# A change to a kernel

A Trainium2 kernel in raw Bass. Each change is traced through the code before it is run; then its result is given, and at the end why.

## The inputs

From the reference program:

~~~python
kernel_name = 'mk_hybrid_d1_jaxref_r4_e9aa7d'
~~~

The reference program's inputs, by name, type and shape:

~~~text
L0_attn_a_x: float32 [8, 512, 256]
L0_attn_a_w_qkv: float32 [256, 3072]
L0_attn_a_w_conv: float32 [16, 1, 13, 1]
L0_attn_a_w_fc: float32 [1024, 256]
L0_attn_a_b_fc: float32 [256]
L0_attn_b_Wq: float32 [256, 256]
L0_attn_b_Wk: float32 [256, 256]
L0_attn_b_Wv: float32 [256, 256]
L0_attn_b_Wo: float32 [256, 256]
L0_ffn_v_first: float32 [4, 512, 256]
L0_ffn_capital_shares: float32 [3]
L0_ffn_ln1_w: float32 [256]
L0_ffn_ln1_b: float32 [256]
L0_ffn_ln2_w: float32 [256]
L0_ffn_ln2_b: float32 [256]
L0_ffn_Wr: float32 [256, 256]
L0_ffn_Wv: float32 [256, 256]
L0_ffn_Wo: float32 [256, 256]
L0_ffn_Ws: float32 [256, 256]
L0_ffn_K_rwkv: float32 [2, 256, 1024]
L0_ffn_V_rwkv: float32 [2, 1024, 256]
L0_ffn_conf_rwkv: float32 [2, 256]
L0_ffn_W1: float32 [256, 256]
L0_ffn_W2: float32 [256, 256]
L0_ffn_W3: float32 [256, 256]
L0_ffn_conf_trans: float32 [256]
L0_ffn_w_diff: float32 [256]
L0_ffn_W_aff: float32 [256, 3]
L0_ffn_W_bridge: float32 [256, 256]
~~~

## The kernel

This version passes the check below. Parts that the changes do not touch are left out, as marked.

~~~python
from contextlib import ExitStack
import concourse.bass as bass
import numpy as np
from concourse import mybir
from concourse.alu_op_type import AluOpType as ALU
F32 = mybir.dt.float32
F32R = mybir.dt.float32r
BF16 = mybir.dt.bfloat16
ACT = mybir.ActivationFunctionType
AX_X = mybir.AxisListType.X
MAX_ALL = bass.bass_isa.ReduceOp.max
P = 128
B, T, C = 8, 512, 256
TT = T // P
CT = C // P
# ... lines 16 to 35 left out
        self.data = [ctx.enter_context(nc.psum_tensor(f"bank{b}", [P, T], F32)) for b in range(8)]
# ... lines 37 to 39 left out
class Fills:
    def __init__(self, banks, order, rounds=1):
        self.banks = banks
        self.before = list(banks.used)
# ... lines 44 to 46 left out
            self.place[name] = (b, self.each[b])
            self.each[b] += 1
        banks.used = [u + n * rounds for u, n in zip(banks.used, self.each)]
    def data(self, *name):
        return self.banks.data[self.place[name][0]]
    def filled(self, *name):
        return self.banks.bank_full[self.place[name][0]]
    def released(self, *name):
        return self.banks.bank_free[self.place[name][0]]
    def full(self, it, *name):
        b, k = self.place[name]
        return self.banks.bank_full[b], self.before[b] + it * self.each[b] + k + 1
    def read(self, it, *name):
        b, k = self.place[name]
        return self.banks.bank_free[b], self.before[b] + it * self.each[b] + k + 2
    def free(self, it, *name):
        b, k = self.place[name]
        return self.banks.bank_free[b], self.before[b] + it * self.each[b] + k + 1
class Signals:
    def __init__(self, nc):
        self.nc, self.stack, self.numbers = nc, ExitStack(), []
    def sem(self, name):
        handle = self.stack.enter_context(self.nc.semaphore(name))
        self.numbers.append(handle.num)
        return handle
class Core:
    def __init__(self, nc, ctx):
        self.nc = nc
        self.banks = Banks(nc, ctx)
        self.x = ctx.enter_context(nc.sbuf_tensor("x_tokens", [P, B * XB], F32))
        self.ident = ctx.enter_context(nc.sbuf_tensor("ident", [P, P], F32))
        self.neg_half = ctx.enter_context(nc.sbuf_tensor("neg_half", [P, TT], F32))
        self.setup_done = ctx.enter_context(nc.semaphore("setup_done"))
        self.ident_loaded = ctx.enter_context(nc.semaphore("ident_loaded"))
        self.last, self.signals = None, Signals(nc)
    def next_stage(self):
        if self.last is not None:
            self.last.stack.close()
        self.last, self.signals = self.signals, Signals(self.nc)
    def clear_last(self, eng):
        numbers = sorted(self.last.numbers)
        starts = [n for n in numbers if n - 1 not in numbers]
# ... lines 89 to 94 stand in the diff
BATCHES_H = B // HALVES
LANDMARKS_H = BATCHES_H * M
PROJ = NP
GP = NP // 2
GROUPS = NP // GP
def landmarks(core, la, dram):
    nc, banks, x = core.nc, core.banks, core.x
    with ExitStack() as ctx:
        sem = core.signals.sem
        buf = lambda name, shape: sbuf(nc, ctx, name, shape)
        wqk, pool16 = buf("wqk", [P, CT, 2 * INNER]), buf("lm_pool", [P, P // LG])
        stats, mv = buf("lm_stats", [P, B, TT, 6]), buf("lm_mv", [P, B, TT, 2])
        var, rstd, nm, nmr = (buf(n, [P, B, TT]) for n in ("lm_var", "lm_rstd", "lm_nm", "lm_nmr"))
        ring = [buf(f"lm_xn{n}", [P, TT, C]) for n in range(2)]
        xsum = buf("lm_xsum", [P, CT, B * M])
        neg_max, row_sum, row_rcp = (buf(n, [P, B, NP]) for n in ("lm_neg_max", "lm_row_sum", "lm_row_rcp"))
        ql, kl = (buf(n, [P, NP, B * M]) for n in ("ql", "kl"))
        a, aT = buf("a", [P, B, NP, M]), buf("aT", [P, BATCHES_H, NP, M])
        wv_raw = la.v[:].rearrange("p t n -> p (t n)")
        later = wv_raw.rearrange("p (b j m) -> p b j m", b=BATCHES_H, m=M)
        spare = [a[:, b:b + 2].rearrange("p b j m -> p (b j m)").rearrange("p (t c) -> p t c", c=C) for b in (BATCHES_H, BATCHES_H + 2)]
        xn_of = lambda b: (la.xn, ring[0], ring[1], ring[0], spare[0], spare[1], ring[1], ring[0])[b]
        aT_of = lambda b: aT[:, b] if b < BATCHES_H else later[:, b - BATCHES_H]
        names = ("stats_done", "mv_done", "norm_steps", "xn_done", "max_done", "exp_done", "sum_done", "rcp_done", "a_done", "rows_summed",
                 "columns_summed", "zeroed", "eyes_done", "wv_hi", "wv_lo", "centred")
        s = {n: sem("lm_" + n) for n in names}
        x_loaded = [sem(f"x_loaded{b}") for b in range(B)]
        w_loaded, consts_loaded, wv_loaded = sem("wqk_loaded"), sem("lm_consts_loaded"), sem("wv_loaded")
        stored, stored_first = sem("landmarks_stored"), sem("landmarks_stored_first")
        NORM_STEPS, CONSTS, ZEROED, EYES = 4, 32, 4, 3
        work = [("pool", b) for b in range(BATCHES_H)] + [("proj", 0, i) for i in range(PROJ)]
        work += [("sim", 0), ("pool", 4), ("pool", 5), ("sim", 1), ("pool", 6), ("pool", 7), ("sim", 2), ("sim", 3)]
        for i in range(PROJ):
            work += [("proj", 1, i)] + ([("aT", i // 2)] if i in (1, 3, 5) else [])
        work += [("sim", 4), ("sim", 5), ("aT", 3), ("sim", 6), ("aT", 4), ("sim", 7), ("aT", 5), ("aT", 6), ("aT", 7)]
        homes, used = {"pool": (0, 1), "proj": (2, 3, 4), "sim": (5, 6), "aT": (7,)}, {}
        order = []
        for name in work:
            n = used[name[0]] = used.get(name[0], -1) + 1
            order.append((name, homes[name[0]][n % len(homes[name[0]])]))
        fl = Fills(banks, order)
        full, free, read = (lambda *n: fl.full(0, *n)), (lambda *n: fl.free(0, *n)), (lambda *n: fl.read(0, *n))
        grid = lambda ap: ap[:].rearrange("p (j m) -> p j m", m=M)
        spread = lambda ap: ap.unsqueeze(2).to_broadcast([P, NP, M])
        with nc.Block() as block:
            @block.sync
            def _(sp):
                for bank_free in banks.bank_free:
                    sp.sem_inc(bank_free, 1)
        with nc.Block() as block:
            @block.sync
            def _(sp):
# ... lines 147 to 172 left out
                sp.dma_start(core.ident[:], dram["ident"]).then_inc(core.ident_loaded, 16)
# ... lines 174 to 186 left out
                sp.wait_ge(core.ident_loaded, 16)
            @block.scalar
            def _(act):
                def centre(b):
                    act.wait_ge(s["norm_steps"], (b + 1) * NORM_STEPS)
                    if b in (3, 6, 7):
                        act.wait_ge(*full("pool", {3: 1, 6: 2, 7: 3}[b]))
                    for t in range(TT):
                        nc.scalar.activation(xn_of(b)[:, t, :], cols(x, b * XB + t * C, C), ACT.Identity, bias=nmr[:, b, t:t + 1],
                                             scale=rstd[:, b, t:t + 1]).then_inc(s["xn_done"], 1)
# ... lines 197 to 247 left out
            def _(pool):
# ... lines 249 to 253 left out
                def deviation(b):
                    pool.wait_ge(s["mv_done"], (b + 1) * TT)
                    g.tensor_scalar(var[:, b], mv[:, b, :, 1], EPS, None, ALU.add).then_inc(s["norm_steps"], 1)
                    pool.wait_ge(s["norm_steps"], b * NORM_STEPS + 1)
                    g.tensor_tensor(rstd[:, b], var[:, b], core.neg_half[:], ALU.pow).then_inc(s["norm_steps"], 1)
                    pool.wait_ge(s["norm_steps"], b * NORM_STEPS + 2)
                    g.tensor_tensor(nm[:, b], mv[:, b, :, 0], rstd[:, b], ALU.mult).then_inc(s["norm_steps"], 1)
                    pool.wait_ge(s["norm_steps"], b * NORM_STEPS + 3)
                    g.tensor_scalar(nmr[:, b], nm[:, b], -1.0, None, ALU.mult).then_inc(s["norm_steps"], 1)
# ... lines 263 to 277 left out
            def _(dve):
                v = nc.vector
                for b in range(B):
# ... lines 281 to 283 left out
                    for t in range(TT):
                        dve.wait_ge(s["stats_done"], b * TT + t + 1)
                        v.bn_aggr(mv[:, b, t, :], stats[:, b, t, :]).then_inc(s["mv_done"], 1)
# ... lines 287 to 320 left out
            def _(pe):
                def pool(b):
                    pe.wait_ge(s["xn_done"], (b + 1) * TT)
# ... lines 324 to 425 left out
def layer_a(core, la, dram):
    nc, banks, x = core.nc, core.banks, core.x
    HH = NP // 2
    PASSES = ((0, 0), (0, 1), (1, 0))
    with ExitStack() as ctx:
# ... lines 431 to 435 left out
        split = lambda name, shape: [sbuf(nc, ctx, f"{name}_{part}", shape, F32R) for part in ("hi", "lo")]
# ... lines 437 to 448 left out
        names = ("stats_done", "mv_done", "var_done", "rstd_done", "xn_done", "max1_done", "exp1_done", "sum1_done", "rcp1_done",
                 "probs1_done", "max3_done", "rcp3_done", "bias_added", "hi_done", "t1_done")
# ... lines 451 to 469 left out
        fills = Fills(banks, [(n, i % 4) for i, n in enumerate(order)] + [(("av3", 0), 4), (("av3", 1), 5), (("y", 0), 4), (("y", 1), 5)], B)
        inverse_order = [((*n, g), 6 + g) for n in INVERSE_STEPS for g in range(GROUPS)]
        inverse_fills = Fills(banks, inverse_order, B)
# ... lines 473 to 489 left out
        with nc.Block() as block:
            @block.sync
            def _(sp):
# ... lines 493 to 502 left out
            def _(dve):
                def statistics(n):
                    dve.wait_ge(s["xn_done"], n * TT)
                    for t in range(TT):
                        nc.vector.bn_stats(stats[:, t, :], cols(x, n * XB + t * C, C)).then_inc(s["stats_done"], 1)
                    for t in range(TT):
                        dve.wait_ge(s["stats_done"], n * TT + t + 1)
                        nc.vector.bn_aggr(mv[:, t, :], stats[:, t, :]).then_inc(s["mv_done"], 1)
                def normalise(n):
                    dve.wait_ge(s["rstd_done"], n + 1)
                    for t in range(TT):
                        nc.vector.tensor_scalar(xn[:, t, :], cols(x, n * XB + t * C, C), mv[:, t, 0:1], rstd[:, t:t + 1],
                                                ALU.subtract, ALU.mult).then_inc(s["xn_done"], 1)
                def second_part(it, *name):
                    hi, lo = parts_of[name]
                    dve.wait_ge(s["hi_done"], it * len(parts_of) + part_at[name] + 1)
# ... lines 519 to 629 left out
                dve.sem_inc(s["mv_done"], TT)
                dve.sem_inc(s["xn_done"], TT)
                rounds(batch, step)
            @block.gpsimd
            def _(pool):
                def inverse_deviation(n):
                    pool.wait_ge(s["mv_done"], (n + 1) * TT)
                    nc.gpsimd.tensor_scalar(rstd[:], mv[:, :, 1], EPS, None, ALU.add).then_inc(s["var_done"], 1)
                    pool.wait_ge(s["var_done"], n + 1)
                    nc.gpsimd.tensor_tensor(rstd[:], rstd[:], core.neg_half[:], ALU.pow).then_inc(s["rstd_done"], 1)
                def batch(it, last, mark):
                    if not last:
                        inverse_deviation(it + 1)
                    pool.wait_ge(s["xn_done"], it * TT + TT)
# ... lines 644 to 655 left out
                pool.sem_inc(s["rstd_done"], 1)
                rounds(batch, lambda fl, it, i: None)
            @block.scalar
            def _(act):
# ... lines 660 to 662 left out
                def first_part(it, *name):
                    act.wait_ge(*fills.full(it, *name))
                    nc.scalar.activation(parts_of[name][0], fills.data(*name)[:], ACT.Copy).then_inc(s["hi_done"], 1)
# ... lines 666 to 741 left out
            def _(pe):
# ... lines 743 to 745 left out
                def begin(it, *name):
                    return begin_in(fills, it, *name)
                steps = [(k, a, b) for k in range(CT) for a, b in PASSES]
                def from_xn(it, name, t, weight):
                    data = begin(it, *name)
# ... lines 751 to 767 left out
                def scores3(it, j):
                    data = begin(it, "s3", j)
# ... lines 770 to 772 left out
                def turn3(it, j):
                    pe.wait_ge(*fills.read(it, "s3", j))
                    data = begin(it, "e3T", j)
                    for t in range(TT):
                        last = nc.tensor.transpose(data[:, t * P:(t + 1) * P], e3[:, j % 2, t * P:(t + 1) * P], core.ident[:])
                    last.then_inc(fills.filled("e3T", j), 1)
                def values3(it, j):
                    half, jj = j // HH, j % HH
                    if jj == 0:
                        for t in range(TT):
                            pe.wait_ge(*fills.read(it, "v", half, t))
                        begin(it, "av3", half)
# ... lines 785 to 828 left out
                def convolve(it, j):
                    data = begin(it, "c", j)
# ... lines 831 to 839 left out
                def batch(it, last, mark):
                    if it:
                        mark(0)
                    pe.wait_ge(s["xn_done"], it * TT + TT)
                    for k in range(CT):
                        data = begin(it, "xT", k)
                        for t in range(TT):
                            last = nc.tensor.transpose(data[:, t * P:(t + 1) * P], xn[:, t, k * P:(k + 1) * P], core.ident[:])
                        last.then_inc(fills.filled("xT", k), 1)
                    pe.wait_ge(s["landmarks_loaded"], it * 64 + 64)
                    for name, weight, diag in (("u", la.wqT, kl_diag), ("g", la.wkT, ql_diag)):
                        for k in range(4):
                            data = begin(it, name, k)
# ... lines 853 to 886 left out
                    data = begin(it, "avT")
# ... lines 888 to 893 left out
                    for k in range(4):
                        data = begin(it, "fc", k)
# ... lines 896 to 900 left out
                    for j in range(1, NP + 1):
                        if 2 <= j < NP - 1:
                            convolve(it, j + 1)
                        if j == 1:
                            for k in range(4):
                                pe.wait_ge(*fills.read(it, "fc", k))
                            for k in range(2):
                                begin(it, "y", k)
# ... lines 909 to 944 left out
class FeedForward:
    def __init__(self, nc, ctx, run):
        self.run = run
        split = lambda name, shape: [sbuf(nc, ctx, f"{name}_{part}_{run}", shape, F32R) for part in ("hi", "lo")]
        self.kbuf = [sbuf(nc, ctx, f"k_rwkv{b}_{run}", [P, KW], F32R) for b in range(2)]
        self.k_bias = [sbuf(nc, ctx, f"k_bias{b}_{run}", [P, HT]) for b in range(2)]
# ... lines 951 to 962 left out
def router(core, ff, moe, ctx, dram, x_out):
    nc, banks, x = core.nc, core.banks, core.x
    run, prepares = ff.run, ff.run == 0
    buf = lambda name, shape, dtype=F32: sbuf(nc, ctx, f"{name}_{run}", shape, dtype)
    split = lambda name, shape: [buf(f"{name}_{part}", shape, F32R) for part in ("hi", "lo")]
    sem = lambda name: core.signals.sem(f"{name}_{run}")
# ... lines 969 to 984 left out
    top, either, wc, wc_eps, rcp = (buf(n, [P, TT]) for n in ("f_top", "f_either", "f_wc", "f_wc_eps", "f_rcp"))
# ... lines 986 to 998 left out
    names = ("stats_done", "mv_done", "norm_steps", "xn_done", "xq_done", "xT_hi", "gate_done", "gate2_done", "g_hi", "g_lo", "x1_added",
             "stats2_done", "mv2_done", "norm2_steps", "hq_done", "hT_hi", "t_hi", "t_lo", "route_steps", "sig_done", "x_steps",
             "position_done", "counted", "consts_done", "empty_done", "offsets_done", "flags_done", "w_hi_done", "w_lo_done", "biased", "k_ready", "last_t_lo")
# ... lines 1002 to 1020 left out
    for n, (name, _, _) in enumerate(parts):
# ... lines 1022 to 1042 left out
    for j in range(B + 1):
# ... lines 1044 to 1051 left out
        elif j == B:
            order += [("route", m), ("u", m, 0), ("routeT", m), ("u", m, 1), ("rank", m)] + pair("w3", m)
# ... lines 1054 to 1058 left out
        order += pair("w3", m) + [("rank", m)] if 0 < j < B else []
# ... lines 1060 to 1062 left out
    fl = Fills(banks, [(name, n % 8) for n, name in enumerate(order)])
    full, free, read = (lambda *n: fl.full(0, *n)), (lambda *n: fl.free(0, *n)), (lambda *n: fl.read(0, *n))
    with nc.Block() as block:
        @block.sync
        def _(sp):
# ... lines 1068 to 1156 left out
        def _(dve):
            def ready(*waits):
                for wait in waits:
                    dve.wait_ge(*wait)
# ... lines 1161 to 1163 left out
            def statistics(n):
                if n:
                    ready((s["mv_done"], n * TT))
                if n >= 2:
                    ready((s["xq_done"], (n - 1) * TT), (s["xn_done"], (n - 1) * TT), (s["norm_steps"], (n - 1) * NORM_STEPS))
                for t in range(TT):
                    nc.vector.bn_stats(stats[:, t, :], cols(x, n * XB + t * C, C)).then_inc(s["stats_done"], 1)
                for t in range(TT):
                    ready((s["stats_done"], n * TT + t + 1))
                    nc.vector.bn_aggr(mv[:, n % 2, t, :], stats[:, t, :]).then_inc(s["mv_done"], 1)
            def normalise(n):
                ready((s["norm_steps"], (n + 1) * NORM_STEPS))
                if n:
                    ready(full("xT", n - 1, CT - 1))
                for t in range(TT):
                    nc.vector.tensor_scalar(xq[:, t, :], cols(x, n * XB + t * C, C), mv[:, n % 2, t, 0:1], both[:, n % 2, t:t + 1],
                                            ALU.subtract, ALU.mult).then_inc(s["xq_done"], 1)
# ... lines 1181 to 1195 left out
            def route(n):
# ... lines 1197 to 1221 left out
                v.tensor_tensor(row[:, :, COEF_COL], coef[:, :, 0], coef[:, :, 1], ALU.add).then_inc(s["position_done"], 1)
                v.tensor_scalar(row[:, :, ID_COL], ids[:], float(n * T), None, ALU.add).then_inc(s["position_done"], 1)
                v.tensor_scalar(left[:], ids[:], -1.0, float(LAST - n * T), ALU.mult, ALU.add).then_inc(s["position_done"], 1)
                ready((s["position_done"], n * 5 + 3), (s["counted"], n * 3 + 1))
                v.scalar_tensor_tensor(out=down_by[:], in0=up[:], scalar=1.0, in1=left[:], op0=ALU.subtract, op1=ALU.mult).then_inc(
                    s["position_done"], 1)
            def place(n):
                ready(full("rank", n), (s["position_done"], n * 5 + 4))
                nc.vector.tensor_tensor(position[:, n], fl.data("rank", n)[:, 0:TT], down_by[:], ALU.subtract).then_inc(s["position_done"], 1)
                nc.vector.tensor_reduce(up_count[:], up[:], AX_X, ALU.add).then_inc(s["counted"], 1)
                ready((s["counted"], n * 3 + 2), (s["position_done"], n * 5 + 5))
# ... lines 1233 to 1235 left out
            def add_third(n):
                ready((s["x1_added"], n * 2 + 2))
                for t in range(TT):
                    bank = ("w3", n, t // 2)
# ... lines 1240 to 1261 left out
            def last_third_lo():
                for k in range(CT):
                    ready((s["t_hi"], (B - 1) * CT + k + 1))
                    nc.vector.tensor_tensor(tT[1][:, k], gt[:, k], tT[0][:, k].bitcast(F32), ALU.subtract).then_inc(s["last_t_lo"], 1)
            def first_sum(j):
                ready((s["xn_done"], (j + 1) * TT), (s["x1_added"], j * 2))
# ... lines 1268 to 1293 left out
            if prepares:
# ... lines 1295 to 1297 left out
                for k in range(CT):
                    nc.vector.tensor_scalar(offsets[:, k, :], core.ident[:], 0.0, norm_of(3, k), ALU.mult, ALU.add).then_inc(
# ... lines 1300 to 1356 left out
        def _(pool):
            g_ = nc.gpsimd
            def ready(*waits):
                for wait in waits:
                    pool.wait_ge(*wait)
            def deviations(n):
                step = 0
                def after(instruction):
                    nonlocal step
                    step += 1
                    instruction.then_inc(s["norm_steps"], 1)
                    ready((s["norm_steps"], n * NORM_STEPS + step))
                ready((s["mv_done"], (n + 1) * TT))
                if n >= 2:
                    ready((s["xq_done"], (n - 1) * TT), (s["xn_done"], (n - 1) * TT))
# ... lines 1372 to 1385 left out
            def scatter(n):
                ready((s["position_done"], n * 5 + 5))
# ... lines 1388 to 1407 left out
            for j in range(B + 1):
# ... lines 1409 to 1411 left out
                if m >= 0:
                    ready((s["xn_done"], (m + 1) * TT), (s["xq_done"], (m + 1) * TT))
# ... lines 1414 to 1418 left out
                if j == B - 1:
                    second_deviation(j)
                    second_part(gt, tT, "t_hi", "t_lo", m)
                elif j < B:
                    if m >= 0:
                        second_part(gt, tT, "t_hi", "t_lo", m)
# ... lines 1425 to 1431 left out
        def _(act):
# ... lines 1433 to 1442 left out
            def prepare(j):
                for part_name in PREPARED.get(j, []):
# ... lines 1445 to 1449 left out
                    src, (hi, _), scale = section(*part_name)
# ... lines 1451 to 1463 left out
            def centre(n):
                act.wait_ge(s["norm_steps"], (n + 1) * NORM_STEPS)
# ... lines 1466 to 1468 left out
                for t in range(TT):
                    nc.scalar.activation(xn[:, t, :], cols(x, n * XB + t * C, C), ACT.Identity, bias=nmr[:, n % 2, t:t + 1],
                                         scale=rstd[:, n % 2, t:t + 1]).then_inc(s["xn_done"], 1)
            for j in range(B + 1):
# ... lines 1473 to 1503 left out
                def third():
                    for k in range(CT):
                        act.wait_ge(*read("u", m, k))
                        nc.scalar.activation(tT[0][:, k], gt[:, k], ACT.Copy).then_inc(s["t_hi"], 1)
# ... lines 1508 to 1521 left out
                        first_part(("xT", j + 1, k), xT[0][:, k], "xT_hi")
                if prepares and j in (2, 3):
                    act.wait_ge(*full("kb", j - 2))
                    nc.scalar.activation(ff.k_bias[j - 2][:], fl.data("kb", j - 2)[:, 0:HT], ACT.Copy).then_inc(fl.released("kb", j - 2), 1)
                    act.wait_ge(*read("kb", j - 2))
                    act.sem_inc(s["k_ready"], 1)
        @block.tensor
        def _(pe):
            def begin(*name):
                pe.wait_ge(*free(*name))
                return fl.data(*name)
            steps = [(k, a, b) for k in range(CT) for a, b in PASSES]
            def weights(name):
                if prepares:
                    pe.wait_ge(s["w_lo_done"], count_to[name])
                else:
                    pe.wait_ge(back[name], 32)
            def to_features(name, weight, src, outs=range(CT)):
                for o in outs:
                    data = begin(*name, o)
                    for n, (k, a, b) in enumerate(steps):
                        last = nc.tensor.matmul(data[:], square[weight][a][:, k, o * P:(o + 1) * P], src[b][:, k], start=n == 0,
                                                stop=n == len(steps) - 1)
                    last.then_inc(fl.filled(*name, o), 1)
            def to_tokens(name, src, weight):
                for bank in range(2):
                    data = begin(*name, bank)
                    for t in (2 * bank, 2 * bank + 1):
                        for n, (k, a, b) in enumerate(steps):
                            last = nc.tensor.matmul(data[:, t % 2 * C:(t % 2 + 1) * C], src[a][:, k, t * P:(t + 1) * P],
                                                    square[weight][b][:, k, :], start=n == 0, stop=n == len(steps) - 1)
                    last.then_inc(fl.filled(*name, bank), 1)
            def turn(name, src):
                for k in range(CT):
                    data = begin(*name, k)
                    for t in range(TT):
                        last = nc.tensor.transpose(data[:, t * P:(t + 1) * P], src(t, k), core.ident[:])
                    last.then_inc(fl.filled(*name, k), 1)
            def biases(name, piece, norm, column, outs, first, ends):
                pe.wait_ge(raw_loaded[piece_at[piece] % RAW_RING], 16 * (piece_at[piece] // RAW_RING + 1))
                for o, k, at in outs:
                    last = nc.tensor.matmul(fl.data(*name)[:, column + o:column + o + 1], raw[piece_at[piece] % RAW_RING][:, at:at + P],
# ... lines 1564 to 1569 stand in the diff
                pe.wait_ge(norms_loaded, NORMS)
                begin("early")
                biases(("early",), "Wr", 1, 0, square_outs, True, False)
                biases(("early",), "Wv", 1, 2, square_outs, False, True)
                pe.wait_ge(s["biased"], 2)
                pe.sem_inc(fl.filled("early"), 1)
            for j in range(B + 1):
                m = j - 1
                if j < B:
                    for k in range(CT):
                        pe.wait_ge(*read("xT", j, k))
                    if j == 0:
                        weights("Wr")
                    to_features(("r", j), "Wr", xT)
                    if j == 0:
                        weights("Wv")
                    to_features(("v", j), "Wv", xT)
                if prepares and j == 0:
                    pe.wait_ge(small_loaded, SMALL)
                    data = begin("product")
                    for o in range(CT):
                        for k in range(CT):
                            last = nc.tensor.matmul(data[:, o * C:(o + 1) * C], wsT[:, k, o * P:(o + 1) * P], w2[:, k, :], start=k == 0,
                                                    stop=k == CT - 1)
                    last.then_inc(fl.filled("product"), 1)
                    pe.wait_ge(s["offsets_done"], CT)
                    data = begin("middle")
                    biases(("middle",), "W1", 3, 6, square_outs, True, False)
                    for k in range(CT):
                        nc.tensor.matmul(data[:, 8:16], offsets[:, k, :], raw_router[:, k, :], start=False, stop=False, skip_group_check=True)
                    pe.wait_ge(*read("product"))
                    for o in range(CT):
                        for k in range(CT):
                            last = nc.tensor.matmul(data[:, 4 + o:5 + o], product[:, k, o * P:(o + 1) * P], norm_of(1, k), start=False,
                                                    stop=k == CT - 1, skip_group_check=True)
                    last.then_inc(fl.filled("middle"), 1)
                if m >= 0:
                    pe.wait_ge(s["hq_done"], (m + 1) * TT)
                    turn(("hT", m), lambda t, k: hq[:, m % 2, t, k * P:(k + 1) * P])
                def route():
                    for k in range(CT):
                        pe.wait_ge(*read("hT", m, k))
                    if m == 0:
                        weights("router")
                    data = begin("route", m)
                    for n, (k, a, b) in enumerate(steps):
                        last = nc.tensor.matmul(data[0:8, :], router_w[a][:, k, :], hT[b][:, k], start=n == 0, stop=n == len(steps) - 1)
                    last.then_inc(fl.filled("route", m), 1)
                def turn_logits():
                    pe.wait_ge(*read("route", m))
                    data = begin("routeT", m)
                    for t in range(TT):
                        last = nc.tensor.transpose(data[:, t * 8:(t + 1) * 8], logitsT[0:8, t * P:(t + 1) * P], core.ident[0:8, 0:8])
                    last.then_inc(fl.filled("routeT", m), 1)
                def attention():
                    if j == 0:
                        weights("Wo")
                    pe.wait_ge(s["g_lo"], (j + 1) * CT)
                    to_tokens(("att", j), gT, "Wo")
                def third():
                    if m == 0:
                        weights("W3")
                    pe.wait_ge(*((s["last_t_lo"], CT) if j == B else (s["t_lo"], (m + 1) * CT)))
                    to_tokens(("w3", m), tT, "W3")
                def rank():
                    pe.wait_ge(s["counted"], m * 3 + 1)
                    data = begin("rank", m)
                    if m == 0:
                        pe.wait_ge(s["consts_done"], 3)
                    nc.tensor.matmul(data[:, 0:TT], tri[:], up[:], start=True, stop=False, skip_group_check=True)
                    for t in range(1, TT):
                        nc.tensor.matmul(data[:, t:TT], ones[:], up[:, t - 1:t].to_broadcast([P, TT - t]), start=False, stop=False,
                                         skip_group_check=True)
                    last = nc.tensor.matmul(data[:, 0:TT], ones[:], earlier[:].to_broadcast([P, TT]), start=False, stop=True,
                                            skip_group_check=True)
                    last.then_inc(fl.filled("rank", m), 1)
                if j == B - 1:
                    route()
                    turn_logits()
                    attention()
                    to_features(("s", j), "WsW2", xT)
                    to_features(("u", m), "W1", hT)
                    third()
                    rank()
                elif j == B:
                    route()
                    to_features(("u", m), "W1", hT, (0,))
# ... lines 1657 to 1662 stand in the diff
                        weights("WsW2")
                    to_features(("s", j), "WsW2", xT)
                    if m >= 0:
                        route()
                        if m == 0:
                            weights("W1")
                        to_features(("u", m), "W1", hT)
                        turn_logits()
                    attention()
                    pe.wait_ge(s["xq_done"], (j + 2) * TT)
                    turn(("xT", j + 1), lambda t, k: xq[:, t, k * P:(k + 1) * P])
                    if m >= 0:
                        third()
                        rank()
                if prepares and j in (2, 3):
                    e = j - 2
                    begin("kb", e)
                    for k in range(CT):
                        biases(("kb", e), ("K", e, k), 3, 0, [(c, k, c * P) for c in range(HT)], k == 0, k == CT - 1)
                    pe.wait_ge(s["biased"], 3 + 2 * (e + 1))
                    pe.sem_inc(fl.filled("kb", e), 1)
            data = begin("total")
            pe.wait_ge(*read("rank", B - 1))
            nc.tensor.matmul(data[:, 0:1], ones[:], earlier[:], start=True, stop=True).then_inc(fl.filled("total"), 1)
def experts(core, ff, moe, ctx, x_out):
    nc, banks = core.nc, core.banks
    run = ff.run
    buf = lambda name, shape, dtype=F32: sbuf(nc, ctx, f"{name}_{run}", shape, dtype)
    split = lambda name, shape: [buf(f"{name}_{part}", shape, F32R) for part in ("hi", "lo")]
    sem = lambda name: core.signals.sem(f"{name}_{run}")
    rows, hT = buf("e_rows", [P, 2, RT, ROW]), split("e_hT", [P, 2, CT, ROWS])
    r, sq, h2 = buf("e_relu", [P, 2, 2, ROWS]), buf("e_square", [P, 2, 2, ROWS]), split("e_hidden", [P, SQ_RING, 2, ROWS])
    y, token, scale = buf("e_y", [P, 2, RT, C]), buf("e_token", [P, 3, RT], mybir.dt.uint32), buf("e_scale", [P, 3, RT])
    names = ("hT_hi", "taken", "relu_done", "square_hi", "square_done", "hidden_done", "y_done")
    s = {n: sem("e_" + n) for n in names}
    rows_loaded = [sem(f"rows_loaded{p}") for p in range(2)]
    k_loaded = [sem(f"k_loaded{p}") for p in range(2)]
    of_parity = lambda p: (TILES + 1 - p) // 2
    added = lambda p, tiles: (moe.added[p], (run * of_parity(p) + tiles) * RT * 16)
    flat = lambda ap: ap.rearrange("p c n -> p (c n)")
    sequence = [0, TILES - 1, *range(1, TILES - 1)]
# ... lines 1704 to 1713 left out
    fl = Fills(banks, order)
    full, free, read = (lambda *n: fl.full(0, *n)), (lambda *n: fl.free(0, *n)), (lambda *n: fl.read(0, *n))
    with nc.Block() as block:
        @block.sync
        def _(sp):
# ... lines 1719 to 1738 left out
        def _(dve):
            def ready(*waits):
                for wait in waits:
                    dve.wait_ge(*wait)
# ... lines 1743 to 1779 left out
        def _(pool):
# ... lines 1781 to 1790 left out
        def _(act):
# ... lines 1792 to 1813 left out
        def _(pe):
            steps = [(k, a, b) for k in range(CT) for a, b in PASSES]
            def begin(*name):
                pe.wait_ge(*free(*name))
                return fl.data(*name)
            def turn(i):
                pe.wait_ge(rows_loaded[i % 2], 16 * (i // 2 + 1))
                data = begin("hT", i)
                for k in range(CT):
                    for t in range(RT):
                        last = nc.tensor.transpose(data[:, k * ROWS + t * P:k * ROWS + (t + 1) * P], rows[:, i % 2, t, k * P:(k + 1) * P],
                                                   core.ident[:])
                last.then_inc(fl.filled("hT", i), 1)
            def hidden(q):
# ... lines 1828 to 1832 left out
                data = begin("h", q)
# ... lines 1834 to 1839 left out
            def second(q, expert):
                i, c = divmod(q, QT)
                pe.wait_ge(s["hidden_done"], q + 1)
                if c == 0:
                    begin("e", i)
# ... lines 1845 to 1878 left out
STACK_BUFS = 4
# ... lines 1880 to 1886 left out
def layer_b(core, moe, dram):
    nc, banks, x = core.nc, core.banks, core.x
    with ExitStack() as ctx:
# ... lines 1890 to 1909 left out
        names = ("loaded", "consts_done", "ones_done", "rows_done", "rows_stored", "rows_loaded", "stats_done", "mv_done", "var_done", "rstd_done", "xn_done", "turn_done", "rot_done",
                 "hi_done", "rest_done", "mid_done", "lo_done", "parts_stored", "max_split", "max_stored", "first_stored", "keys_turned", "keys_rotated", "keys_rest", "keys_split", "rcp_done",
# ... lines 1912 to 1914 left out
        stack_loaded = [sem(f"b_stack_loaded{b}") for b in range(STACK_BUFS)]
# ... lines 1916 to 1961 left out
        fl = Fills(banks, order)
# ... lines 1963 to 1965 left out
        with nc.Block() as block:
            @block.sync
            def _(sp):
# ... lines 1969 to 1971 left out
                def spread(n, step):
# ... lines 1973 to 1981 left out
                    for row, c in enumerate((Q_PARTS, K_PARTS_B)[side]):
                        sp.dma_start(stacked[side][b][row * DB:(row + 1) * DB, :, :],
                                     parts_out[at, c].rearrange("(h d) t -> d h t", d=DB)).then_inc(stack_loaded[b], 16)
# ... lines 1985 to 1993 left out
                for c in range(3):
                    sp.dma_start(parts_out[0, c], parts[c][:, 0]).then_inc(s["first_stored"], 16)
                sp.wait_ge(s["keys_split"], 1)
                for c in range(3):
                    sp.dma_start(parts_out[1, c], parts[c][:, 1]).then_inc(s["first_stored"], 16)
                sp.wait_ge(s["first_stored"], 96)
                for side in range(2):
                    for row, c in enumerate((Q_PARTS, K_PARTS_B)[side]):
                        sp.dma_start(stacked[side][0][row * DB:(row + 1) * DB, :, :],
                                     parts_out[side, c].rearrange("(h d) t -> d h t", d=DB)).then_inc(stack_loaded[0], 16)
# ... lines 2004 to 2016 left out
                for b in range(STACK_BUFS):
                    sp.wait_ge(stack_loaded[b], B * 2 // STACK_BUFS * 2 * len(Q_PARTS) * 16)
                    sp.wait_ge(max_loaded[b], B * 2 // STACK_BUFS * 16)
            @block.vector
            def _(dve):
                def ready(*waits):
                    for wait in waits:
                        dve.wait_ge(*wait)
                def statistics(n):
                    ready((x_back[n], 16), (s["xn_done"], n * TT), (s["rstd_done"], n))
                    for t in range(TT):
                        nc.vector.bn_stats(stats[:, t, :], cols(x, n * XB + t * C, C)).then_inc(s["stats_done"], 1)
                    for t in range(TT):
                        ready((s["stats_done"], n * TT + t + 1))
                        nc.vector.bn_aggr(mv[:, t, :], stats[:, t, :]).then_inc(s["mv_done"], 1)
                def normalise(n):
                    ready((s["rstd_done"], n + 1))
                    if n:
                        ready(full("xT", n - 1, CT - 1))
                    for t in range(TT):
                        nc.vector.tensor_scalar(xn[:, t, :], cols(x, n * XB + t * C, C), mv[:, t, 0:1], rstd[:, t:t + 1],
                                                ALU.subtract, ALU.mult).then_inc(s["xn_done"], 1)
                def swap(n, step):
                    at = n * 4 + step
                    ready(full("qk", n, step))
                    if at == 3:
                        ready((s["keys_split"], 1))
# ... lines 2044 to 2048 left out
                def first_keys():
# ... lines 2050 to 2054 left out
                    ready((s["hi_done"], 2))
                    v_.tensor_tensor(rotated[:, 1], rotated[:, 1], parts[0][:, 1], ALU.subtract).then_inc(s["keys_rest"], 1)
                    ready((s["mid_done"], 2))
                    v_.tensor_tensor(parts[2][:, 1], rotated[:, 1], parts[1][:, 1], ALU.subtract).then_inc(s["keys_split"], 1)
# ... lines 2059 to 2112 left out
            def _(pool):
                g = nc.gpsimd
                def ready(*waits):
                    for wait in waits:
                        pool.wait_ge(*wait)
                def deviation(n):
                    ready((s["mv_done"], (n + 1) * TT), (s["xn_done"], n * TT))
                    g.tensor_scalar(var1[:], mv[:, :, 1], EPS, None, ALU.add).then_inc(s["var_done"], 1)
                    ready((s["var_done"], n + 1))
                    g.tensor_tensor(rstd[:], var1[:], core.neg_half[:], ALU.pow).then_inc(s["rstd_done"], 1)
# ... lines 2123 to 2128 left out
                def split_rest(n, step):
                    at = n * 4 + step
                    ready((s["hi_done"], at + 1))
# ... lines 2132 to 2166 left out
            def _(act):
# ... lines 2168 to 2177 left out
                def high(n, step):
                    at = n * 4 + step
                    act.wait_ge(*((s["keys_rotated"], 1) if (n, step) == FIRST_KEYS else (s["rot_done"], by_pool(at))))
                    if at in (2, 3):
                        act.wait_ge(s["first_stored"], 96)
                    elif at >= 4:
                        act.wait_ge(s["parts_stored"], (at - 3) * 48)
                    nc.scalar.activation(parts[0][:, at % 2], rotated[:, at % 2], ACT.Copy).then_inc(s["hi_done"], 1)
# ... lines 2186 to 2225 left out
                for dst, src in ((ident16, core.ident[:]), (masks, raw_masks[:, T:])):
# ... lines 2227 to 2251 left out
            def _(pe):
                def begin(*name):
                    pe.wait_ge(*free(*name))
                    return fl.data(*name)
                def scores(pair, u, turned):
# ... lines 2257 to 2259 left out
                    data = begin(*name)
# ... lines 2261 to 2275 left out
                def misc(name):
                    kind, n = name[0], name[1]
                    if kind == "xT":
                        pe.wait_ge(s["xn_done"], (n + 1) * TT)
# ... lines 2280 to 2288 left out
                        pe.wait_ge(*read("pv", n))
                    if kind == "max":
                        pe.wait_ge(s["max_split"], (n * 2 + name[2] + 1) * SPLITS)
                    data = begin(*name)
                    if kind in ("xT", "attT"):
                        src, k = (xn if kind == "xT" else att), name[2]
                        for t in range(TT):
                            last = nc.tensor.transpose(data[:, t * P:(t + 1) * P], src[:, t, k * P:(k + 1) * P], core.ident[:])
                    if kind == "qk":
                        f, side = divmod(name[2], 2)
                        for k in range(CT):
                            last = nc.tensor.matmul(data[:], (wq, wk)[side][:, k, f * P:(f + 1) * P], xnT[:, k], start=k == 0, stop=k == CT - 1)
                    if kind in ("v", "out"):
                        src, weight = (xnT, wv) if kind == "v" else (attT, wo)
                        for t in (2 * name[2], 2 * name[2] + 1):
                            for k in range(CT):
                                last = nc.tensor.matmul(data[:, t % 2 * C:(t % 2 + 1) * C], src[:, k, t * P:(t + 1) * P], weight[:, k, :],
                                                        start=k == 0, stop=k == CT - 1)
                    if kind == "max":
                        for t in range(TT):
                            last = nc.tensor.matmul(data[0:MAX_PARTS * HEADS_H, t * P:(t + 1) * P],
                                                    max_parts[:, (n * 2 + name[2]) % 2, t].rearrange("p c h -> p (c h)"), ident16[:], start=True,
                                                    stop=True)
                    if kind == "o":
                        for t in range(TT):
                            last = nc.tensor.transpose(data[:, t * P:(t + 1) * P], oT[:, t * P:(t + 1) * P], core.ident[:])
                    last.then_inc(fl.filled(*name), 1)
                def products(quad, tiles):
                    n, q = divmod(quad, NQUADS)
                    if 0 in tiles:
                        for k in range(CT):
                            pe.wait_ge(*read("v", n, k))
                        pe.wait_ge(*read("st", quad * 2 + 1, last_unit))
                        begin("pv", quad)
                    data = fl.data("pv", quad)
                    for kt in tiles:
                        size = T - kt * P
                        for i in range(QUAD):
                            pair, e = quad * 2 + i // 2, i % 2
                            u, at = {0: (2 * e, 0), 1: (2 * e + 1, P), 2: (4, 2 * P * e), 3: (2 * e + 1, 0)}[kt]
                            last = nc.tensor.matmul(data[i * 32:(i + 1) * 32, kt * P:], v[:, n % 2, kt, q * QUAD + i, :],
                                                    probsT[:, pair % PROBS_RING, u, at:at + size], start=kt == 0, stop=kt == TT - 1,
# ... lines 2331 to 2336 stand in the diff
                    for u in range(len(UNITS)):
                        if turned_at(slot) is not None:
                            if u == 0 and slot % PAIRS_H == 0:
                                half = half_of(slot)
                                pe.wait_ge(max_loaded[half % STACK_BUFS], 16 * (half // STACK_BUFS + 1))
                                if half == 0:
                                    pe.wait_ge(s["ones_done"], ONES)
                                    pe.wait_ge(s["rows_loaded"], STACK_BUFS * 16)
                            scores(slot, u, True)
                        pair = scored(slot)
# ... lines 2347 to 2352 stand in the diff
                            for name in misc_early(slot):
                                misc(name)
                        if u == 2 and pv_at(slot)[0] is not None:
                            products(*pv_at(slot))
                        if u == 3:
                            for name in misc_late(slot):
                                misc(name)
def program(nc, dram, out_dram):
    with ExitStack() as ctx:
        core = Core(nc, ctx)
        moe = Experts(nc, ctx)
        with ExitStack() as layer:
            la = AttentionA(nc, layer, core.signals)
            landmarks(core, la, dram)
            layer_a(core, la, dram)
        core.next_stage()
        feed_forward(core, moe, 0, dram, moe.x)
        core.next_stage()
        layer_b(core, moe, dram)
        core.next_stage()
        feed_forward(core, moe, 1, dram, out_dram)
def shape_constants():
    ident = np.eye(P, dtype=np.float32)
    centre = np.zeros((P, BAND), np.float32)
    centre[np.arange(P), np.arange(P) + PAD] = 1
    feature = np.arange(P) % DB
    frequency = np.float32(1) / np.float32(10000) ** (np.arange(0, DB, 2, dtype=np.float32) / np.float32(DB))
    angle = np.arange(T, dtype=np.float32)[None, :] * frequency[feature // 2][:, None]
    sign = np.where(feature % 2 == 0, np.float32(-1), np.float32(1))[:, None]
    above = np.where(np.arange(P)[None, :] > np.arange(P)[:, None], np.float32(-1e30), np.float32(0))
    return {
        "ident": ident,
        "i64": np.concatenate([np.eye(M, dtype=np.float32)] * 2),
        "tri": np.triu(np.ones((P, P), np.float32), 1),
        "ids": np.arange(T, dtype=np.float32).reshape(TT, P).T,
        "starts": np.tile(np.arange(TILES, dtype=np.float32) * ROWS, (P, 1)),
        "band_centre": centre,
        "pool": np.repeat(np.eye(P // LG, dtype=np.float32), LG, axis=0),
        "cos": np.cos(angle).astype(np.float32),
        "sin": (np.sin(angle) * sign).astype(np.float32),
        "masks": np.concatenate([np.zeros((P, T - P), np.float32), above, above.T, above.T], axis=1),
# ... lines 2394 to 2426 left out
~~~

## The check

Each version is built for the chip and then run in the instruction-level simulator with its race detector on. The run must end, and the outputs must be finite and agree with the reference within bounds. A version can fail by a data race, a semaphore race, a deadlock, NaN or inf, wrong values, a read of memory that it has not written, or a refusal by the build. The simulator fills memory that was never written with NaN and refuses most reads of bytes that still belong to an earlier tile.

## Change 1, to the kernel above

~~~diff
--- before.py
+++ after.py
@@ -89,6 +89,9 @@
         ends = [n + 1 for n in numbers if n + 1 not in numbers]
         for first, end in zip(starts, ends):
             eng.sem_clear(range(first, end))
+def keep_awake(core, data, n):
+    for _ in range(n):
+        core.nc.tensor.transpose(data[:, 0:P], core.ident[:], core.ident[:])
 def sbuf(nc, ctx, name, shape, dtype=F32):
     return ctx.enter_context(nc.sbuf_tensor(name, shape, dtype))
 HALVES = 2
@@ -1564,6 +1567,16 @@
                                             norm_of(norm, k), start=first and (o, k) == outs[0][0:2], stop=ends, skip_group_check=True)
                 last.then_inc(s["biased"], 1)
             square_outs = [(o, k, k * C + o * P) for o in range(CT) for k in range(CT)]
+            spare = banks.data[7]
+            keep_awake(core, spare, 8)
+            pe.wait_ge(s["mv_done"], TT)
+            keep_awake(core, spare, 9)
+            pe.wait_ge(s["norm_steps"], 3)
+            keep_awake(core, spare, 6)
+            pe.wait_ge(s["norm_steps"], 8)
+            keep_awake(core, spare, 4)
+            pe.wait_ge(s["xq_done"], 2)
+            keep_awake(core, spare, 3)
             pe.wait_ge(s["xq_done"], TT)
             turn(("xT", 0), lambda t, k: xq[:, t, k * P:(k + 1) * P])
             if prepares:
@@ -1657,6 +1670,14 @@
                     turn_logits()
                     to_features(("u", m), "W1", hT, (1,))
                     rank()
+                    spare = begin("w3", m, 0)
+                    keep_awake(core, spare, 10)
+                    pe.wait_ge(s["position_done"], m * 5 + 5)
+                    keep_awake(core, spare, 6)
+                    pe.wait_ge(s["t_hi"], m * CT + 1)
+                    keep_awake(core, spare, 5)
+                    pe.wait_ge(s["last_t_lo"], 1)
+                    keep_awake(core, spare, 4)
                     third()
                 else:
                     if j == 0:
@@ -2331,6 +2352,20 @@
                                                     skip_group_check=True)
                     if TT - 1 in tiles:
                         last.then_inc(fl.filled("pv", quad), 1)
+                def until_stacked():
+                    for wait, n in (((s["hi_done"], 2), 8), ((s["keys_split"], 1), 8), ((s["first_stored"], 96), 8), ((stack_loaded[0], 64), 8),
+                                    ((stack_loaded[0], 96), 8), ((stack_loaded[0], 128), 8), ((stack_loaded[0], 160), 8)):
+                        pe.wait_ge(*wait)
+                        keep_awake(core, spare, n)
+                spare = banks.data[5]
+                pe.wait_ge(core.ident_loaded, 16)
+                keep_awake(core, spare, 6)
+                pe.wait_ge(s["mv_done"], TT)
+                keep_awake(core, spare, 10)
+                pe.wait_ge(s["rstd_done"], 1)
+                keep_awake(core, spare, 4)
+                pe.wait_ge(s["xn_done"], 2)
+                keep_awake(core, spare, 3)
                 pe.wait_ge(s["loaded"], LOADS)
                 pe.wait_ge(s["consts_done"], CONSTS)
                 for slot in range(FIRST_SLOT, SLOTS):
@@ -2347,6 +2382,8 @@
                         if pair is not None:
                             if u == 0 and pair % PAIRS_H == 0:
                                 half = half_of(pair)
+                                if half == 0:
+                                    until_stacked()
                                 pe.wait_ge(stack_loaded[half % STACK_BUFS], 2 * len(Q_PARTS) * 16 * (half // STACK_BUFS + 1))
                             scores(pair, u, False)
                         if u == 1:
~~~

### Trace

1. Hunks in order.
 - Hunk 1 adds `keep_awake(core, data, n)`: n TensorE transposes of `core.ident` into `data[:, 0:P]`, with no semaphore.
 - Hunk 2 (router, both runs) sends 8, 9, 6, 4 and 3 transposes into `banks.data[7]`. Between them are waits on `mv_done` TT, `norm_steps` 3 and 8, and `xq_done` 2.
 - Hunk 3 (router, j == B) takes `begin("w3", m, 0)` and writes 10, 6, 5 and 4 transposes. Its waits are `position_done`, `t_hi` and `last_t_lo`.
 - Hunk 4 (layer_b) defines `until_stacked` and writes `banks.data[5]` at the head of the PE stream. Its waits are `ident_loaded`, `mv_done`, `rstd_done` and `xn_done`.
 - Hunk 5 calls `until_stacked()` before the first scored pair of half 0.

2. Is the helper's instruction legal? The input and identity are both `core.ident`, [128,128] F32 in SBUF. The output is 128 F32 columns of one bank, 512 bytes inside 2 KiB. PE writes PSUM, and the transpose keeps the input dtype. The operands are the same kind as in `turn`, which uses a F32 source with `core.ident[:]`. Legal.

3. Is `core.ident` written before the first added read? It is loaded in landmarks by `sp.dma_start(core.ident[:], dram["ident"]).then_inc(core.ident_loaded, 16)`. SP waits for 16 inside that block, and router and layer_b are later blocks. `core.ident_loaded` belongs to Core, not to a stage's Signals, so `clear_last` does not include it. The wait for 16 in layer_b is already met.

4. Hunk 2, bank 7. `fl = Fills(banks, [(name, n % 8) ...])` gives bank 7 to the eighth fill at the earliest. The transposes are the first PE work in this block, so no fill of this router is in bank 7 yet. The last fills of the preceding stage belong to a closed block. The later proper fill comes from PE too, and MATMULs start and complete in program order. No reader of bank 7 can start before its `filled` increment, which PE attaches to a later instruction. So no two engines meet there, and nothing reads the dummy data.

5. Hunk 2, waits. `mv_done` is raised by DVE's four `bn_aggr` for n = 0, so TT = 4 is reachable. `norm_steps` is raised through `after`, and each increment is followed by a wait for that very count, so 3 and 8 name one sequence. `NORM_STEPS` is left out. If it is at least 8, the value is an ancestor of `normalise(0)`. If it is less, 8 needs batch 1's deviations, and the printed lines give those no dependence on PE. `xq_done` 2 comes from the second of four DVE instructions on one in-order queue. The old wait for `xq_done` TT follows. No cycle shows.

6. Hunk 3, m = 7. `begin("w3", 7, 0)` waits for the bank's release, and `third()` begins the same name with the same value, already met. No count moves, since `keep_awake` increments nothing. The fill's first matmul has `start=n == 0`, so the dummy data in columns 0 to 127 is overwritten. `filled("w3", 7, 0)` is raised only after the real products, so `add_third` cannot read early.

7. Can its waits hang? `position_done` 7*5+5 = 40: each n gives three increments in `route`, one from `scalar_tensor_tensor` and one in `place`, all on DVE. `place(7)` needs `full("rank", 7)`, and `rank()` stands just above. `t_hi` 15 needs ACT's first copy after `read("u", 7, 0)`, and both u fills are issued. `last_t_lo` 1 follows `t_hi` 15 on DVE. The old `third()` waits for CT of that semaphore anyway. The DVE order of `place(7)` against `add_third(7)` is left out; the order list puts rank before w3. No cycle is printed.

8. Hunk 4, start of layer_b. Bank 5 is written before any fill of the block. `mv_done` TT comes from the four `bn_aggr` of the first batch, `rstd_done` 1 from Pool, and `xn_done` 2 from DVE's second `tensor_scalar`. None waits for a PE fill for n = 0: `normalise` waits for `full("xT", n - 1, ...)` only `if n`. These single-engine increments are in order.

9. Hunk 5, bank 5. `until_stacked` writes `banks.data[5]` without `begin`, after slots from FIRST_SLOT have run `misc`. Does a live xT, qk or v fill sit in bank 5? The homes of layer_b are in left-out lines. If bank 5 belongs to pv or to scores, it is untouched before pair 0. The lines that decide this are not printed, so no finding rests on it.

10. Hunk 5, the first waits. `hi_done` 2 is also what DVE waits for in `first_keys`. `keys_split` 1 has one increment. `first_stored` 96 is the sum of 3 + 3 DMAs of 16, so only the whole set meets it. All are ancestors of the old `stack_loaded[0]` wait, so none adds a hang.

11. Hunk 5, the partial values. After 96, SP issues, for each side and each row of the part lists, `.then_inc(stack_loaded[0], 16)`. There is no wait between these DMAs. The old PE wait is `2 * len(Q_PARTS) * 16`, the total. The length is left out; six parts would make 192, with 64, 96, 128 and 160 below it and reachable. With four parts the total would be 128, and 160 would need a later half. The staircase of values fits six.

12. Which increments meet `stack_loaded[0]` ≥ 64? With twelve DMAs in flight, any four complete ones do, or engine completions from more of them. The Trainium skill's DMA page says that completion is not FIFO per issuing engine, and that DMAs in flight on one semaphore let one's early completions fill another's count. The value 64 therefore identifies no particular transfers; the same holds for 96, 128 and 160. Nothing is read on the strength of these waits, and the full wait still precedes `scores`, so stacked data stay correct. But the wait itself is one that different unordered increments can meet.

13. Does the printed code elsewhere take such a middle value? `first_stored` 96, `landmarks_loaded` it*64+64 and the final `stack_loaded` drain are full totals. `x_loaded{b}` gives separate semaphores to separate loads; `rows_loaded{p}` and `k_loaded{p}` give one to all loads of a parity. So the new values have no counterpart among the printed waits, and the race detector meets the pattern for the first time here.

14. Weighing. Hunks 1 to 4 close on block order, PE program order and single-engine counts. Bank 5 in `until_stacked` stays open for lack of lines. The ranking fault is `(stack_loaded[0], 64)`: it is present on every schedule, since the SP loop puts all its DMAs on one semaphore with no wait between. The forecast is a semaphore race at that wait. What remains for a pass is a detector that accepts partial DMA counts, with the full wait before `scores` guarding the data.

Verdict before the run: it fails with a semaphore race (chance of passing: 36 in 100).

### Result

The version failed with a semaphore race.

~~~text
SemaphoreRace: PE (I-24002) waits for semaphore $158 b_stack_loaded0 >= 64, which can be met by SP (I-20105) (incremented it to 16), SP (I-20106) (incremented it to 32), SP (I-20107) (incremented it to 48), SP (I-20108) (incremented it to 64) and also by SP (I-20111) (incremented it to 112), SP (I-20112) (incremented it to 128), SP (I-20113) (incremented it to 144), SP (I-20114) (incremented it to 160): on hardware the wait may pass after either.
~~~

## Trying a fix

Step 12 found this fault: PE's `b_stack_loaded0 >= 64` can be met by SP I-20105 to I-20108 or I-20111 to I-20114, unordered transfers on one semaphore. Waits 96, 128 and 160 repeat the slip. All four must go; their 32 transposes can follow the full `first_stored` wait.

~~~diff
--- before.py
+++ after.py
@@ -2354,6 +2354,5 @@
                         last.then_inc(fl.filled("pv", quad), 1)
                 def until_stacked():
-                    for wait, n in (((s["hi_done"], 2), 8), ((s["keys_split"], 1), 8), ((s["first_stored"], 96), 8), ((stack_loaded[0], 64), 8),
-                                    ((stack_loaded[0], 96), 8), ((stack_loaded[0], 128), 8), ((stack_loaded[0], 160), 8)):
+                    for wait, n in (((s["hi_done"], 2), 8), ((s["keys_split"], 1), 8), ((s["first_stored"], 96), 40)):
                         pe.wait_ge(*wait)
                         keep_awake(core, spare, n)
~~~

PE then waits on `stack_loaded[0]` only for the full total that already stood before `scores`. `first_stored` 96 needs all six stores, and the first two waits are unchanged. The 40 transposes keep the filler between the stores and the full wait and move no count. The remaining risk is bank 5: its homes are left out, so a live fill there could still give a data race or wrong values. The choice of that bank makes this unlikely, and a pass is expected. Chance of passing: 86 in 100.

The patched version passed the check.

The run confirms that, with the four middle waits gone, the check passes; the patched version was not run on a chip. The patch cures the fault and keeps all 32 transposes, but gives up their spacing across the loads. The forecast's view that bank 5 is unlikely to hold a live fill guesses at left-out homes; the run found no conflict there. The printed lines show no other wait of this kind to mend. No hunk was tested alone.

## Why change 1 failed

On a semaphore that several DMAs in flight raise, an increment that a wait does not count is safe only when it is ordered after the wait or after the increments that the wait counted. The twelve loads, if `Q_PARTS` has six entries, are ordered after neither at a middle value. The Trainium skill's DMA page agrees: completion is not FIFO per issuing engine. Before the change, PE took only the full total for half 0.

Only the checker objects to this use: behind each early wait stand transposes of `core.ident` into bank 5, which read none of the stacked bytes, and the full wait still precedes `scores(pair, u, False)`. An early passage on a chip would shift only the timing of dummy work.

The trace in hindsight. The forecast was right; steps 11, 12 and 14 decided it. Recounted: `first_stored` 3 + 3 DMAs of 16 make 96; `position_done` 7*5+5 = 40; `t_hi` 7*2+1 = 15; six parts give 2*6*16 = 192. Six was an inference in step 11 from a left-out list; increments up to 160 fit it and speak against four parts, whose total is 128, but do not prove it. Step 9 rested on left-out homes: the patched version still writes bank 5 in `until_stacked` and passes, so the simulator found no conflict there. The open DVE order in step 7 and `NORM_STEPS` in step 5 also showed no hang in the patched version, where those hunks are unchanged. The doubt about a lenient detector in step 14 is settled.

To carry over. When a change adds a wait on a semaphore that several DMAs in flight raise, check that every increment it does not count is ordered after the wait or after the increments it counts. A middle value over unordered transfers can be met by different ones, even when only dummy work follows.
